# A change to a kernel

A Trainium2 kernel in raw Bass. Each change is traced through the code before it is run; then its result is given, and at the end why.

## The inputs

From the reference program:

~~~python
kernel_name = 'mk_flamingo_gated_d4_seqx_r8_67a261'
~~~

The reference program's inputs, by name, type and shape:

~~~text
x: float32 [8, 128, 128]
ctx_1024: float32 [8, 128, 128]
fside_BxSxS2_0: float32 [8, 128, 128]
mask_BxSxS2_ik1: int32 [8, 128, 128]
g_xattn: float32 [4]
g_ffn: float32 [4]
L0_xattn_igate_w: float32 [8, 384]
L0_xattn_igate_b: float32 [8]
L0_xattn_fgate_w: float32 [8, 384]
L0_xattn_fgate_b: float32 [8]
L0_xattn_ln_scale: float32 [128]
L0_ffn_Wr: float32 [8, 128]
L0_ffn_br: float32 [8]
L0_ffn_W1: float32 [8, 512, 128]
L0_ffn_b1: float32 [8, 512]
L0_ffn_W2: float32 [8, 128, 512]
L0_ffn_b2: float32 [8, 128]
L1_xattn_wq_w: float32 [128, 128]
L1_xattn_wq_b: float32 [128]
L1_xattn_wk_w: float32 [128, 128]
L1_xattn_wk_b: float32 [128]
L1_xattn_wv_w: float32 [128, 128]
L1_xattn_wv_b: float32 [128]
L1_xattn_dense_w: float32 [128, 128]
L1_xattn_dense_b: float32 [128]
L1_ffn_packed_weight: int32 [4096]
L1_ffn_weight_scale: float32 [1]
L1_ffn_bias: float32 [128]
L2_xattn_wq_k: float32 [128, 128]
L2_xattn_wq_b: float32 [128]
L2_xattn_wk_k: float32 [128, 128]
L2_xattn_wk_b: float32 [128]
L2_xattn_wv_k: float32 [128, 128]
L2_xattn_wv_b: float32 [128]
L2_xattn_wo_k: float32 [128, 128]
L2_xattn_wo_b: float32 [128]
L2_ffn_gate_w: float32 [64, 128]
L2_ffn_w_gate: float32 [64, 96, 128]
L2_ffn_w_up: float32 [64, 96, 128]
L2_ffn_w_down: float32 [64, 128, 96]
L3_xattn_wq: float32 [128, 128]
L3_xattn_wk: float32 [128, 128]
L3_xattn_wv: float32 [128, 128]
L3_xattn_wo: float32 [128, 128]
L3_xattn_rel_bias: float32 [32, 16]
L3_ffn_router_w: float32 [128, 8]
L3_ffn_gate_w: float32 [8, 128, 128]
L3_ffn_up_w: float32 [8, 128, 128]
L3_ffn_down_w: float32 [8, 128, 128]
L3_ffn_shared_gate_w: float32 [128, 256]
L3_ffn_shared_up_w: float32 [128, 256]
L3_ffn_shared_down_w: float32 [256, 128]
~~~

## The kernel

This version passes the check below. Parts that the changes do not touch are left out, as marked.

~~~python
from contextlib import ExitStack
import numpy as np
import concourse.bass as bass
from concourse import mybir
NB, S, D = 8, 128, 128
TOK = NB * S
HALF = TOK // 2
F0, E0 = 512, 8
F2, E2, K2 = 96, 64, 8
F3, E3 = 128, 8
H0, DH0 = 8, 16
NH, DH = 16, 8
CH0 = E0 * F0 // 128
CH2 = E2 * F2 // 128
CH3R = E3 * F3 // 128
CH3 = CH3R + 2
# ... lines 17 to 27 left out
def gated_mix_program(nc, t, out):
    fp32, fp16, bf16 = mybir.dt.float32, mybir.dt.float16, mybir.dt.bfloat16
# ... lines 30 to 32 left out
    with ctx:
# ... lines 34 to 36 left out
        def sem(name):
            if name not in sems:
                sems[name] = ctx.enter_context(nc.semaphore(name))
            return sems[name]
# ... lines 41 to 46 left out
        X = sb("X", [128, NB, D])
        XN = sb("XN", [128, NB, D])
        XH, XL = sb("XH", [128, NB, S], fp16), sb("XL", [128, NB, S], fp16)
        CF = sb("CF", [128, NB, S])
        CHI, CLO = sb("CHI", [128, NB, S], fp16), sb("CLO", [128, NB, S], fp16)
        WF = sb("WF", [128, W_ALL])
        WH, WL = sb("WH", [128, W_ALL], fp16), sb("WL", [128, W_ALL], fp16)
        BF = sb("BF", [4, D])
        BH, BL = sb("BH", [4, D], fp16), sb("BL", [4, D], fp16)
        BR = sb("BR", [128, E0])
        EYE, EYEH = sb("EYE", [128, 128]), sb("EYEH", [128, 128], fp16)
        JMC = sb("JMC", [128, 2])
        FLIP = sb("FLIP", [128, 128], fp16)
        G = sb("G", [128, 8])
        GF = sb("GF", [128, 8])
        LNS = sb("LNS", [128, D])
        LSG = sb("LSG", [128, D])
        FB1 = sb("FB1", [128, D])
        FB1G = sb("FB1G", [128, D])
# ... lines 66 to 70 left out
        B2F, B2H, B2L = sb("B2F", [E0, D]), sb("B2H", [E0, D], fp16), sb("B2L", [E0, D], fp16)
        GPT = sb("GPT", [128, NB, S])
        NMA, NMB = sb("NMA", [128, NB, S], fp16), sb("NMB", [128, NB, S], fp16)
        DGH, DGL = sb("DGH", [128, 128], fp16), sb("DGL", [128, 128], fp16)
        IOTA = sb("IOTA", [128, 8])
        CW = sb("CW", [128, NB, 128], fp16)
        CT = sb("CT", [128, TOK], fp16)
        WRH, WRL = sb("WRH", [128, 8, 128], fp16), sb("WRL", [128, 8, 128], fp16)
# ... lines 79 to 82 left out
        MB = sb("MB", [128, 2, 4, 128], fp16)
        MF = sb("MF", [128, 3, NH])
        QX = sb("QX", [128, 2, 4, S], fp16)
        REC = sb("REC", [128, 128])
        AT = sb("AT", [128, 2, S])
        ATH, ATL = sb("ATH", [128, 2, S], fp16), sb("ATL", [128, 2, S], fp16)
# ... lines 89 to 91 left out
        UF, DF = sb("UF", [128, 2, 256]), sb("DF", [128, 2, 128])
        UH, UL = sb("UH", [128, 2, 256], fp16), sb("UL", [128, 2, 256], fp16)
        DNH, DNL = sb("DNH", [128, 2, 128], fp16), sb("DNL", [128, 2, 128], fp16)
        SEL = sb("SEL", [128, 2, 128], fp16)
        SELE = sb("SELE", [128, E0, 128], fp16)
        PS = ctx.enter_context(nc.psum_tensor("PS", [128, 8 * 512], fp32))
        def bank(i, n=1):
            return PS[:, 512 * i:512 * (i + n)]
# ... lines 100 to 104 left out
        TLO = piece(6144, 2048, fp16).rearrange("p (e n) -> p e n", e=4)
        KU, QU = (piece(at, 4 * TOK, fp16).rearrange("p (g b s) -> p g b s", g=4, b=NB) for at in (8192, 10240))
        TBF = (piece(2048, 2048), piece(4096, 2048))
        TBH, TBL = (piece(at, 4096, fp16).rearrange("p (i n) -> p i n", i=2) for at in (12288, 14336))
        WG = piece(13440, 384).rearrange("p (c n) -> p c n", c=3)
        WGH, WGL = (piece(at, 256, fp16).rearrange("p (c g v n) -> p c g v n", c=2, g=2, v=2) for at in (13824, 13952))
        IG, FG, EG, LF, CS, AG, MG, NG = (piece(4352 + 128 * i, 128) for i in range(8))
        AGT, ENT = piece(5376, 128), piece(5504, 128)
        MGH, MT = piece(5632, 128, fp16), piece(5696, 128, fp16)
        MGL = piece(5760, 128, fp16)
# ... lines 115 to 118 left out
        SELC = sb("SELC", [128, NB * H0], fp16)
# ... lines 120 to 123 left out
        QSH, QSL = (piece(at, 2 * TOK, fp16).rearrange("p (j b s) -> p j b s", j=2, b=NB) for at in (5952, 6976))
# ... lines 125 to 132 left out
        LG, LE, LM, LK = (piece(at, NB * E2).rearrange("p (b e) -> p b e", b=NB) for at in (6144, 6656, 7168, 7680))
        M8 = sb("M8", [128, NB, 8])
        I8 = sb("I8", [128, NB, 8], u32)
        I8F = sb("I8F", [128, NB, 2])
        ZS = sb("ZS", [128, 4, NB])
        SG, TG, HF = (piece(at, 1024).rearrange("p (i n) -> p i n", i=2) for at in (1024, 2048, 3072))
        HHI, HLO = (piece(at, 2048, fp16).rearrange("p (u i n) -> p u i n", u=2, i=2) for at in (4096, 5120))
# ... lines 140 to 142 left out
        WB = [piece(at, 1024) for at in (8192, 9216)]
        SG1 = (SG, TG)
# ... lines 145 to 147 left out
        WT = sb("WT", [128, 128], fp16)
        WSC = sb("WSC", [128, 1])
        AMX = sb("AMX", [128, 4, NB])
        XS = piece(7168, NB * D).rearrange("p (b d) -> p b d", b=NB)
        XQ = piece(16384, NB * D, fp16).rearrange("p (b d) -> p b d", b=NB)
        XQT = sb("XQT", [128, NB, D], fp16)
# ... lines 154 to 157 left out
        def settled(eng, name):
            eng.sem_inc(sem("settled_" + name), 1)
# ... lines 160 to 187 left out
        def pool_zeros(pool, b):
            if b < 4:
                pool.memset(V32[:, 2 * b:2 * b + 2], 0.0).then_inc(sem("consts32"), 1)
            else:
                pool.memset((MB, CW, WRH, WRL)[b - 4][:], 0.0).then_inc(sem(("consts32", "consts", "consts_wr", "consts_wr")[b - 4]), 1)
        def context_act(act):
            act.wait_ge(sem("ld_ctxt"), 16)
            for i in range(2):
                h = slice(4 * i, 4 * i + 4)
                act.activation(CHI[:, h, :], CF[:, h, :], ACT.Copy).then_inc(sem("c_high"), 1)
        def values_act(act):
            act.wait_ge(sem("ld_ctok"), 16)
            act.wait_ge(sem("ones_vp"), 1)
            act.activation(VP.rearrange("p b h d -> p (b h) d")[:, :, 0:DH0],
                           CTOK.rearrange("p (n d) -> p n d", d=DH0), ACT.Copy).then_inc(sem("v_in"), 1)
# ... lines 203 to 227 left out
        def late_dve(dve, k):
# ... lines 229 to 238 left out
            if k == 1:
                dve.tensor_copy(WH[:, 812:W_ALL], WF[:, 812:W_ALL]).then_inc(sem("w_high"), 1)
                dve.wait_ge(sem("w_high"), 2)
                for wq in WQ:
                    dve.tensor_scalar(WH[:, wq], WF[:, wq], DH ** -0.5, None, ALU.mult).then_inc(sem("w_high"), 1)
            if k == 2:
                dve.wait_ge(sem("ld_late"), 16 * len(LATE))
                dve.wait_ge(sem("ld_late"), 16 * len(LATE))
                for a in range(2):
                    dve.tensor_scalar(BQK[:, a, 0, :], BQK[:, a, 0, :], DH ** -0.5, None, ALU.mult).then_inc(sem("scaled"), 1)
                dve.wait_ge(sem("scaled"), 2)
                for i in range(2):
                    dve.tensor_scalar(LOB[:, :, i, :], BQK[:, :, i, :], LOM[:, i:i + 1], None, ALU.mult).then_inc(sem("lob"), 1)
            if k == 3:
                dve.tensor_scalar(DGH[:], EYE[:], MASK_HI, None, ALU.mult).then_inc(sem("eyes"), 1)
                dve.tensor_scalar(DGL[:], EYE[:], MASK_LO, None, ALU.mult).then_inc(sem("eyes"), 1)
                dve.wait_ge(sem("ld_late"), 16 * len(LATE))
                dve.tensor_scalar(FB1G[:], FB1[:], G[:, 5:6], None, ALU.mult).then_inc(sem("fb1_gained"), 1)
            if k in (4, 5):
                dve.wait_ge(sem("ld_late"), 16 * len(LATE))
                dve.tensor_scalar((NMA, NMB)[k - 4][:].rearrange("p b s -> p (b s)"), MI[:, k - 4, :], -MASK_UNIT, MASK_UNIT,
                                  ALU.mult, ALU.add).then_inc(sem("eyes"), 1)
# ... lines 261 to 264 left out
            if k == 6:
                unpack_dve(dve)
                dve.wait_ge(sem("w_low"), 4)
                for wq in WQ:
                    dve.scalar_tensor_tensor(WL[:, wq], WF[:, wq], DH ** -0.5, WH[:, wq], ALU.mult, ALU.subtract)\
# ... lines 270 to 276 left out
        def ln_mean(dve, k, b, s):
            dve.wait_ge(sem("ln_stat"), NB * k + b + 1)
            if not (isinstance(b, int) and s == b):
# ... lines 280 to 286 left out
        def ln_apply(eng, k, b, s, to, src=X):
            eng.wait_ge(sem("ln_rstd"), NB * k + b + 1)
            eng.tensor_scalar(XN[:, to, :], src[:, b, :], MV[:, s, 0:1], RSTD[:, s:s + 1],
                              ALU.subtract, ALU.mult).then_inc(sem("ln_xn"), 1)
        def norm_dve(dve, k, between=None):
# ... lines 292 to 297 left out
            for b in range(NB):
                ln_apply(dve, k, b, b, b)
# ... lines 300 to 308 left out
        def half_apply_dve(dve, k, i):
            for b in range(4 * i, 4 * i + 4):
                ln_apply(dve, k, b, b, b)
# ... lines 312 to 327 left out
        def turn_act(act, j, halves=(0, 1), at=(0, 1)):
            for i in halves:
                act.wait_ge(sem("xt_turned"), NB * j + 4 * (i + 1))
                act.activation(XH[:, 4 * i:4 * i + 4, :].rearrange("p b s -> p (b s)"), bank(at[i]), ACT.Copy)\
# ... lines 332 to 343 left out
        def turn_one_act(act, j, b):
            act.wait_ge(sem("xt_turned"), NB * j + b + 1)
            act.activation(XH[:, b, :], bank(7)[:, 128:256], ACT.Copy).then_inc(sem("xt_high"), 1)
# ... lines 347 to 387 left out
        def gates_dve(dve):
# ... lines 389 to 400 left out
            dve.tensor_tensor_scan(CS, ONE[:], LF, 0.0, ALU.mult, ALU.add).then_inc(sem("g_rows"), 1)
# ... lines 402 to 409 left out
            dve.scalar_tensor_tensor(MT, MGH, NEGB[:, 0:1], MG, ALU.mult, ALU.add).then_inc(sem("g_max"), 1)
# ... lines 411 to 415 left out
        def queries_dve(dve):
            dve.wait_ge(sem("ld_jmc"), 16)
            dve.wait_ge(sem("xt_low"), NB)
            for dst, src in ((QSH, XH), (QSL, XL)):
                for j in range(2):
                    dve.tensor_scalar(dst[:, j], src[:], JMC[:, j:j + 1], None, ALU.mult).then_inc(sem("q_heads"), 1)
# ... lines 422 to 428 left out
        def columns_act(act):
            act.wait_ge(sem("ag_turned"), 1)
            act.activation(AGT, bank(7)[:, 0:128], ACT.Copy).then_inc(sem("ag_columns"), 1)
# ... lines 432 to 475 left out
        def weigh_dve(dve, n):
# ... lines 477 to 481 left out
            dve.tensor_tensor(CM[n % 3].rearrange("p (i s) -> p i s", i=2),
                              bank(2 + 2 * w, 2).rearrange("p (i s) -> p i s", i=2)[:, :, 0:256],
                              DM[n % 4].rearrange("p (i s) -> p i s", i=2), ALU.mult).then_inc(sem("m_c"), 1)
# ... lines 485 to 496 left out
        def out_act(act, b):
# ... lines 498 to 500 left out
            act.activation(OT[:, b % 2].rearrange("p w s -> p (w s)"), bank(6)[:, 0:256], ACT.Copy).then_inc(sem("m_out"), 1)
# ... lines 502 to 510 left out
        def heads_dve(dve, b):
# ... lines 512 to 527 left out
            dve.tensor_tensor(HH[:, u, :].rearrange("p (h d) -> p h d", h=H0), sums[:, :, 0:DH0], along(NRM[:, u, :], DH0),
                              ALU.mult).then_inc(sem("m_heads"), 1)
# ... lines 530 to 540 left out
            dve.scalar_tensor_tensor(HA[:, u, :], HH[:, u, :], HMV[:, u, 0:1], LSG[:], ALU.subtract, ALU.mult)\
                .then_inc(sem("h_scaled"), 1)
        def heads_pool(pool, b):
# ... lines 544 to 550 left out
            pool.tensor_tensor(HA[:, u, :], HA[:, u, :], HRS[:, u:u + 1].to_broadcast([128, D]), ALU.mult)\
# ... lines 552 to 558 left out
        def next_pool(pool, b):
            ln_rstd(pool, 1, b, b)
            pool.wait_ge(sem("ln_rstd"), NB + b + 1)
            pool.tensor_scalar(NMR[:, b:b + 1], MV[:, b, 0:1], -1.0, RSTD[:, b:b + 1], ALU.mult, ALU.mult)\
# ... lines 563 to 613 left out
        def mlstm_dve(dve):
            dve.wait_ge(sem("gains_done"), 1)
            dve.wait_ge(sem("ld_lns"), 16)
            dve.tensor_scalar(LSG[:], LNS[:], G[:, 0:1], None, ALU.mult).then_inc(sem("ln_scale"), 1)
# ... lines 618 to 629 left out
        def mlstm_pool(pool):
            pool.wait_ge(sem("n_exp"), 1)
            pool.tensor_scalar(ENT, ENT, 1e-6, None, ALU.add).then_inc(sem("n_eps"), 1)
            for b in range(NB):
                pool_zeros(pool, b)
                heads_pool(pool, b)
                if b >= 2:
                    next_pool(pool, b - 2)
# ... lines 638 to 644 stand in the diff
            logits = bank(2)[:, 0:NB * E].rearrange("p (b e) -> p b e", b=NB)
# ... lines 646 to 652 stand in the diff
                last = products(pe, logits[:, b, :], pairs)
# ... lines 654 to 660 stand in the diff
        def route_act(act, m):
            E = ROUTES[m][0]
# ... lines 663 to 672 stand in the diff
            steps = [0]
            def step(ins, wait=True):
                steps[0] += 1
# ... lines 676 to 682 stand in the diff
            if m == 0:
                dve.wait_ge(sem("ld_br"), 16)
                step(dve.tensor_tensor(lg, logits, over(BR[:], NB), ALU.add))
            else:
                step(dve.tensor_copy(lg, logits))
            for b in range(NB):
                step(dve.max(M8[:, b, :], LG[:, b, 0:E]), b == NB - 1)
            if m == 1:
                step(dve.tensor_tensor(le, lg, along(M8[:, :, 0], E), ALU.subtract))
                assert steps[0] == R_EXP[m]
                for b in range(NB):
                    step(dve.match_replace(LM[:, b, 0:E], M8[:, b, :], LG[:, b, 0:E], -3e38), b == NB - 1)
                step(dve.tensor_tensor(lk, lm, lg, ALU.not_equal))
                dve.wait_ge(sem("r_exp"), m)
                step(dve.tensor_reduce(ZS[:, 0, :], le, AX, ALU.add))
                step(dve.tensor_tensor(le, le, lk, ALU.mult))
                step(dve.tensor_reduce(ZS[:, 1, :], le, AX, ALU.add))
                step(dve.scalar_tensor_tensor(ZS[:, 2, :], ZS[:, 0, :], 1e-20, ZS[:, 1, :], ALU.mult, ALU.add))
# ... lines 701 to 711 stand in the diff
                    .then_inc(sem("r_weights"), 1)
                return
            step(dve.tensor_tensor(lk, over(IOTA[:], NB), along(I8F[:, :, 0], E), ALU.is_equal))
            step(dve.tensor_tensor(lg, over(IOTA[:], NB), along(I8F[:, :, 1], E), ALU.is_equal))
            step(dve.tensor_tensor(lk, lk, lg, ALU.add))
            dve.wait_ge(sem("r_exp"), m)
            step(dve.tensor_reduce(ZS[:, 0, :], le, AX, ALU.add))
# ... lines 719 to 725 stand in the diff
               dict(n=CH3, at=CH0 + CH2, gat=0, gated=True))
        def moe_sp(sp, m, c, u, first=False):
            M = MOE[m]
            a = M["at"] + c
            n = 256 if M["gated"] else 128
            if not first:
                sp.wait_ge(sem("e_up_ready"), 2 * a - 2)
            settled(sp, "sp")
            sp.dma_start(UF[:, u, 0:n], t[f"up{m}"][c]).then_inc(sem(f"e_up_in{u}"), 16)
            if not first:
                sp.wait_ge(sem("e_down_ready"), 2 * a - 2)
            settled(sp, "sp")
# ... lines 738 to 745 stand in the diff
            M = MOE[m]
            a, n = M["at"] + c, 256 if M["gated"] else 128
            if not first:
                if m == 0 or (isinstance(c, int) and c < 2):
                    pool.wait_ge(sem("e_gate"), 2 * a - 2)
                else:
                    pool.wait_ge(sem(f"e_up{m}"), 2 * c - 2)
                if m == 2 and isinstance(c, int) and c < 2:
                    pool.wait_ge(sem("e_up1"), 2 * CH2)
            pool.wait_ge(sem(f"e_up_in{u}"), 16 * (M["at"] // 2 + 1) + 16 * h)
# ... lines 756 to 760 left out
        def moe_pool_down(pool, m, c, u, h, first=False):
            M = MOE[m]
            a = M["at"] + c
            if not first:
                pool.wait_ge(sem("e_down"), 2 * a - 2)
            pool.wait_ge(sem(f"e_down_in{u}"), 16 * (M["at"] // 2 + 1) + 16 * h)
            settled(pool, "pool")
            pool.tensor_copy(DNH[:, u, :], DF[:, u, :]).then_inc(sem("e_down_ready"), 1)
            pool.wait_ge(sem("e_down_ready"), 2 * a + 1)
            pool.tensor_tensor(DNL[:, u, :], DF[:, u, :], DNH[:, u, :], ALU.subtract)\
                .then_inc(sem("e_down_ready"), 1)
        def moe_pe_up(pe, m, c, u, h, hf, first=False):
            M = MOE[m]
# ... lines 774 to 781 stand in the diff
            if M["gated"]:
                if m == 2 and not (isinstance(ga, int) and ga == 0):
                    pe.wait_ge(sem("e_gated"), 2 * ga + hf - 1)
                products(pe, bank(2 + hf), three(UH[:, u, 128:256], UL[:, u, 128:256], XHh[hf], XLh[hf]))\
# ... lines 786 to 793 stand in the diff
                pe.wait_ge(sem("e_own"), 2 * ex + hf - 1)
            if not first:
                settled(pe, "pe")
            pe.matmul(bank(4 + hf), SELE[:, ex, :] if first else SELE[:, bass.ds(ex, 1), :].rearrange("p o n -> p (o n)"),
                      CT[:, HALF * hf:HALF * hf + HALF], start=True, stop=True).then_inc(sem("e_owner"), 1)
        def moe_pe_down(pe, m, c, u, hf, start=False, stop=False, at=6, kept=None):
# ... lines 800 to 806 left out
        def moe_act_silu(act, m, c, u, hf, first=False):
            M = MOE[m]
            a = M["at"] + c
            act.wait_ge(sem("e_gate"), 2 * a + hf + 1)
            if M["gated"]:
                if not (isinstance(c, int) and c == 0):
                    act.wait_ge(sem("e_gated"), 2 * c + hf - 1)
                act.activation(SG[:, hf, :], bank(hf), ACT.Silu).then_inc(sem("e_act"), 1)
# ... lines 815 to 819 left out
        def moe1_act_silu(act, c, u):
            a = CH0 + c
            if not (isinstance(c, int) and c < 2):
# ... lines 823 to 827 left out
        def moe1_act(act):
            def step(c, u):
                if not (isinstance(c, int) and c == CH2 - 1):
                    moe1_act_silu(act, c + 1, 1 - u)
                if isinstance(c, int) and c == 0:
                    moe1_rows_act(act)
                for hf in range(2):
                    moe_act_high(act, 1, c, u, hf)
# ... lines 836 to 838 left out
            with act.Fori(1, CH2 // 2 - 1) as i:
                step(2 * i, 0)
                step(2 * i + 1, 1)
            step(CH2 - 2, 0)
            step(CH2 - 1, 1)
        def moe_act_high(act, m, c, u, hf, early=False):
            M = MOE[m]
            a = M["at"] + c
# ... lines 847 to 853 stand in the diff
                act.wait_ge(sem("e_down"), 2 * a - 4 + hf + 1)
            act.activation(HHI[:, u, hf, :], (bank(4 + hf), HF[:, hf, :])[m // 2] if m else RH[u][:, hf, :], ACT.Copy).then_inc(sem("e_high"), 1)
        def moe_dve_hidden(dve, m, c, u, hf):
            M = MOE[m]
            a, ga = M["at"] + c, M["gat"] + c
# ... lines 859 to 867 stand in the diff
            dve.wait_ge(sem("e_up1"), 2 * c + 2)
            dve.wait_ge(sem("e_low"), 2 * (CH0 + c))
            dst = HF.rearrange("p i n -> p (i n)") if isinstance(c, int) and c < 2 else bank(4, 2)
            dve.tensor_tensor(dst, SG1[u].rearrange("p i n -> p (i n)"), bank(2, 2), ALU.mult).then_inc(sem("w1_gated"), 1)
        def moe1_dve_weigh(dve, c, u, h):
            dve.wait_ge(sem("w1_gated"), c + 1)
            if isinstance(c, int) and c < 2:
                for hf in range(2):
                    dve.wait_ge(sem("w1_spread"), 2 * c + hf + 1)
                    dve.tensor_tensor(bank(4 + hf), HF[:, hf, :], bank(4 + hf), ALU.mult)\
# ... lines 878 to 880 left out
            for hf in range(2):
                dve.tensor_tensor(bank(4 + hf), bank(4 + hf), WB[u][:, HALF * hf:HALF * hf + HALF], ALU.mult)\
                    .then_inc(sem("w1_second" if hf else "w1_first"), 1)
        SPANS = (((0, 96, 0), (96, 128, 1)), ((0, 64, 1), (64, 128, 2)), ((0, 32, 2), (32, 128, 3)))
        def moe1_sp_up(sp, c, u, fresh=False):
# ... lines 886 to 889 left out
        def moe1_sp_down(sp, c, u, fresh=False):
# ... lines 891 to 894 left out
        def moe1_sp_weights(sp, c, ex, k):
            if not (isinstance(c, int) and c < 4):
                sp.wait_ge(sem("w1_first"), c - 1)
                sp.wait_ge(sem("w1_second"), c - 1)
            for lo, hi, j in SPANS[k % 3]:
                settled(sp, "sp")
                sp.dma_start(WB[k % 2][lo:hi, :], t["w1"][bass.ds(ex + j, 1), :].to_broadcast([hi - lo, TOK]))                    .then_inc(sem(f"w1_in{k % 2}"), 16)
        def moe1_sp(sp):
# ... lines 903 to 911 left out
            def step(c, ex, k, up=True, down=True):
                moe1_sp_weights(sp, c, ex, k)
                if up:
                    moe1_sp_up(sp, c + 2, k % 2)
                if down:
                    moe1_sp_down(sp, c, k % 2)
            for k in range(2, 6):
                step(k, 4 * (k // 3), k)
            with sp.Fori(1, CH2 // 6 - 1) as i:
# ... lines 921 to 925 left out
        def moe1_pool(pool):
# ... lines 927 to 929 left out
            def step(c, u, h, up=True, down=True):
                if up:
                    moe_pool_up(pool, 1, c + 2, u, h + 1)
                if down:
                    moe_pool_down(pool, 1, c + 1, 1 - u, h + u)
            step(0, 0, 0)
            step(1, 1, 0)
            with pool.Fori(1, CH2 // 2 - 1) as i:
# ... lines 938 to 956 left out
        def moe1_pe_up(pe, c, u):
            if not (isinstance(c, int) and c == 0):
# ... lines 959 to 961 left out
        def moe1_pe(pe):
            pe.wait_ge(sem("xt_low"), NB * MOE_TURN[1])
            def step(c, u, h):
                static = isinstance(c, int)
                moe1_pe_up(pe, c, u)
                if not (static and c == CH2 - 1):
                    moe1_pe_gate(pe, c + 1, 1 - u, h + u)
                if static and c == 0:
                    moe1_rows_pe(pe)
                if static and c < 2:
                    moe1_pe_select(pe, c)
                if not (static and c == 0):
                    for hf in range(2):
                        moe_pe_down(pe, 1, c - 1, 1 - u, hf, start=static and c == 1)
# ... lines 976 to 978 left out
            with pe.Fori(1, CH2 // 2 - 1) as i:
# ... lines 980 to 992 left out
        def moe1_rows_act(act):
            for i in range(2):
                act.wait_ge(sem("w1_turned"), i + 1)
                act.activation(WROWS[:, HALF * i:HALF * i + HALF], bank(4 + i)[0:E2, :], ACT.Copy).then_inc(sem("w1_rows"), 1)
        def moe_dve_low(dve, m, c, u, hf):
            a = MOE[m]["at"] + c
            dve.wait_ge(sem("e_high"), 2 * a + hf + 1)
            src = (RH[u][:, hf, :], bank(4 + hf), HF[:, hf, :])[m]
            dve.tensor_tensor(HLO[:, u, hf, :], src, HHI[:, u, hf, :], ALU.subtract).then_inc(sem("e_low"), 1)
        def moe_dve_own(dve, ex, hf, first=False):
            dve.wait_ge(sem("e_owner"), 2 * ex + hf + 1)
            if not (isinstance(ex, int) and ex == 0):
                dve.wait_ge(sem("e_kept"), 2 * ex + hf - 1)
            dve.tensor_copy(OWN[:, hf, :], bank(4 + hf)).then_inc(sem("e_own"), 1)
        def moe_dve_keep(dve, ex, hf, at):
            dve.wait_ge(sem("e_own"), 2 * ex + hf + 1)
            dve.wait_ge(sem("e_down"), 8 * ex + 7 + hf)
            settled(dve, "dve")
            dve.copy_predicated(YS[:, HALF * hf:HALF * hf + HALF], OWN[:, hf, :].bitcast(i32), bank(at + hf))\
# ... lines 1012 to 1020 stand in the diff
            for k in range(8):
                step(k, k % 2, k // 2, k // 4, k)
            with eng.Fori(1, E0 // 2) as i:
                for k in range(8):
                    step(8 * i + k, k % 2, 4 * i + k // 2, 2 * i + k // 4, k)
        OUT = (6, 2)
        def moe0_pe(pe):
            pe.wait_ge(sem("ld_late"), 16 * len(LATE))
            def step(c, u, h, ex, k):
                first = isinstance(c, int)
                if first and k == 2:
                    route_turn_pe(pe, 0)
                    pe.wait_ge(sem("r_ct"), 1)
                if k % 4 == 2:
                    for hf in range(2):
                        moe_pe_own(pe, ex, hf, first=first)
                for hf in range(2):
                    moe_pe_up(pe, 0, c, u, h, hf, first=first and c == 0)
                if not (first and c == 0):
                    for hf in range(2):
                        moe_pe_down(pe, 0, c - 1, 1 - u, hf, start=k % 4 == 1, stop=k % 4 == 0, at=OUT[(k + 7) // 4 % 2],
                                    kept=None if first or k % 4 != 1 else 2 * ex - 3)
# ... lines 1043 to 1047 left out
            for hf in range(2):
                products(pe, bank(4 + hf), [(b2, CT[0:E0, HALF * hf:HALF * hf + HALF]) for b2 in (B2H[:], B2L[:])])\
                    .then_inc(sem("e_bias"), 1)
        def moe0_act(act):
            act.wait_ge(sem("ld_late"), 16 * len(LATE))
            def step(c, u, h, ex, k):
                static = isinstance(c, int)
                if static and k == 2:
                    route_act(act, 0)
                for hf in range(2):
                    moe_act_silu(act, 0, c, u, hf, first=static and c < 2)
                    moe_act_high(act, 0, c, u, hf, early=static and c < 2)
            experts(act, step)
        def moe0_dve(dve):
            def step(c, u, h, ex, k):
                for hf in range(2):
                    moe_dve_low(dve, 0, c, u, hf)
                if isinstance(c, int):
                    late_dve(dve, k)
                if k % 4 in (1, 2) and not (isinstance(c, int) and k < 4):
                    moe_dve_keep(dve, ex - 1, k % 4 - 1, OUT[1 - k // 4])
                if k % 4 == 3:
                    for hf in range(2):
                        moe_dve_own(dve, ex, hf, first=isinstance(c, int))
# ... lines 1072 to 1079 left out
        def moe_loads(sp, m):
# ... lines 1081 to 1083 left out
            chunks(sp, m, lambda c, u, h: moe_sp(sp, m, c, u, first=m == 0 and isinstance(c, int)))
        def moe_pool(pool, m):
# ... lines 1086 to 1088 left out
            def step(c, u, h):
                fresh = m == 0 and isinstance(c, int)
                moe_pool_up(pool, m, c, u, h, first=fresh)
                moe_pool_down(pool, m, c, u, h, first=fresh)
            chunks(pool, m, step)
        def moe_pe(pe, m):
            n = MOE[m]["n"]
# ... lines 1096 to 1107 stand in the diff
            if m == 0:
                moe0_pe(pe)
                pe.wait_ge(sem("e_kept"), 2 * E0 - 2)
            else:
                chunks(pe, m, step)
                for hf in range(2):
                    moe_pe_down(pe, m, n - 1, 1, hf, stop=True)
# ... lines 1115 to 1125 left out
                    last = pe.transpose(bank(i)[:, 128 * (b % 4):128 * (b % 4) + 128], YS[:, 128 * b:128 * b + 128], EYE[:])
                last.then_inc(sem("y_turned"), 1)
        def moe_act(act, m):
            n = MOE[m]["n"]
            if m == 0:
                moe0_act(act)
                return
# ... lines 1133 to 1138 stand in the diff
                moe1_act(act)
            else:
                chunks(act, m, step)
            for i in range(2):
                act.wait_ge(sem("e_down"), 2 * (MOE[m]["at"] + n) - 1 + i)
                act.activation(YS[:, HALF * i:HALF * i + HALF], bank(6 + i), ACT.Copy).then_inc(sem("y_out"), 1)
        def moe_dve(dve, m):
            n = MOE[m]["n"]
            def step(c, u, h):
                if m == 1:
                    moe1_dve_gate(dve, c, u)
                    moe1_dve_weigh(dve, c, u, h)
                else:
                    for hf in range(2):
                        moe_dve_hidden(dve, m, c, u, hf)
                for hf in range(2):
                    moe_dve_low(dve, m, c, u, hf)
# ... lines 1156 to 1159 left out
        def moe_x_dve(dve, m, i):
# ... lines 1161 to 1163 left out
            dve.scalar_tensor_tensor(xs, bank(i), G[:, g:g + 1], xs, ALU.mult, ALU.add).then_inc(sem("x_moe"), 1)
# ... lines 1165 to 1180 left out
        def threefold(eng, a):
            if a:
                eng.wait_ge(sem("p_done"), PROJ * a)
            for dst, src in ((WRH, WH), (WRL, WL)):
                src = src[:, W_ATT[a]:W_ATT[a] + 256].rearrange("p (x d) -> p x d", d=DH)
                eng.tensor_copy(dst[:].rearrange("p w (j c d) -> p (w j) c d", j=4, c=4)[:, :, 0:3, :],
# ... lines 1187 to 1218 left out
        def proj_act(act, a, kind, e):
# ... lines 1220 to 1222 left out
            if c == "v":
# ... lines 1224 to 1227 left out
                act.activation(dst, bk.rearrange("p (x j d) -> p x j d", j=4, d=DH), ACT.Copy).then_inc(sem("p_v"), 1)
# ... lines 1229 to 1353 left out
        def att_max_split(dve, a, b, u):
# ... lines 1355 to 1360 left out
            dve.tensor_scalar(mb[:, :, :, 24], mf[0], 1.0 / MAX_UNITS[0], None, ALU.mult).then_inc(sem("a_msplit"), 1)
            dve.wait_ge(sem("a_msplit"), s(1))
            dve.scalar_tensor_tensor(mf[1], mb[:, :, :, 24], -MAX_UNITS[0], mf[0], ALU.mult, ALU.add).then_inc(sem("a_msplit"), 1)
            dve.wait_ge(sem("a_msplit"), s(2))
            dve.tensor_scalar(mb[:, :, :, 25], mf[1], 1.0 / MAX_UNITS[1], None, ALU.mult).then_inc(sem("a_msplit"), 1)
            dve.wait_ge(sem("a_msplit"), s(3))
            dve.scalar_tensor_tensor(mf[2], mb[:, :, :, 25], -MAX_UNITS[1], mf[1], ALU.mult, ALU.add).then_inc(sem("a_msplit"), 1)
            dve.wait_ge(sem("a_msplit"), s(4))
            dve.tensor_copy(mb[:, :, :, 26], mf[2]).then_inc(sem("a_msplit"), 1)
        def att_max_pe(pe, a, b, u):
# ... lines 1371 to 1379 left out
            for g in range(4):
                last = pe.transpose(bank(6).bitcast(fp16)[:, 128 * g:128 * g + 128], MB[:, u, g, :], EYEH[:])
            last.then_inc(sem("a_mt"), 1)
        def att_max_dve(dve, a, b, u):
# ... lines 1384 to 1387 left out
            dve.tensor_tensor(QX[:, u], bank(6).bitcast(fp16)[:, 0:512].rearrange("p (g s) -> p g s", g=4), QU[:, :, b, :], ALU.add)\
# ... lines 1389 to 1415 left out
        def att_group(pool, b, j):
            pool.wait_ge(sem("a_exp"), 4 * (NB + b) + j + 1)
            pool.tensor_tensor(PG[:, j, :].rearrange("p (g s) -> p g s", g=4),
                               PF[:, j, :].rearrange("p (g s) -> p g s", g=4), over(GPT[:, b, :], 4), ALU.mult)\
# ... lines 1420 to 1439 left out
        def att_norm(dve, a, b, u):
# ... lines 1441 to 1446 left out
            dve.tensor_tensor(AT[:, u, :], bank(4 + u)[:, 0:128], REC[:], ALU.mult).then_inc(sem("a_norm"), 1)
        def att_high(act, a, b, u):
# ... lines 1449 to 1452 left out
            act.activation(ATH[:, u, :], AT[:, u, :], ACT.Copy).then_inc(sem("a_at_hi"), 1)
        def att_low(eng, a, b, u):
            n = NB * a + b
            eng.wait_ge(sem("a_at_hi"), n + 1)
            if n >= 2:
                eng.wait_ge(sem("a_out"), n - 1)
            eng.tensor_tensor(ATL[:, u, :], AT[:, u, :], ATH[:, u, :], ALU.subtract).then_inc(sem("a_at_lo"), 1)
# ... lines 1460 to 1471 left out
        def att_x(dve, a, b, u):
            n = NB * a + b
            dve.wait_ge(sem("a_out"), n + 1)
            dve.scalar_tensor_tensor(X[:, b, :], bank(7)[:, 0:128], G[:, a + 1:a + 2], X[:, b, :], ALU.mult, ALU.add)\
# ... lines 1476 to 1543 left out
        def att_dve(dve, a):
            k, j = NEXT[a]
            own = a == 1
# ... lines 1547 to 1560 left out
            for b in range(NB):
# ... lines 1562 to 1565 left out
                if own and b >= 2:
# ... lines 1567 to 1581 left out
                if own and b >= 3:
                    ln_apply(dve, k, b - 3, b - 3, b - 3)
# ... lines 1584 to 1587 left out
            if own:
# ... lines 1589 to 1592 left out
            if a == 0:
                quant_x_dve(dve, 0)
            if own:
                ln_apply(dve, k, NB - 3, NB - 3, NB - 3)
            residual(NB - 2)
            if j:
                turn_one_dve(dve, j, NB - 3)
# ... lines 1600 to 1605 stand in the diff
                half_stats_dve(dve, NORM[1], 0)
# ... lines 1607 to 1613 stand in the diff
        def att_pool(pool, a):
            k = NEXT[a][0]
            for b in range(NB):
                u = b % 2
                if a == 1:
                    for j in range(4):
                        att_group(pool, b, j)
# ... lines 1621 to 1623 left out
                if b >= 2:
                    ln_rstd(pool, k, b - 2, b - 2)
                    ln_apply(pool, k, b - 2, b - 2, b - 2)
# ... lines 1627 to 1629 left out
                    att_low(pool, a, b - 1, 1 - u)
                if a == 0 and b == 0:
                    threefold(pool, 1)
                if a == 0 and 1 <= b < 7:
                    t5_pool(pool, 2 * b - 2)
                    t5_pool(pool, 2 * b - 1)
            if a != 1:
# ... lines 1637 to 1644 stand in the diff
            pe.matmul(bank(3)[0:NH, :], RB[:], OH[:].rearrange("k i n -> k (i n)"), start=True, stop=True)\
                .then_inc(sem("t5_values"), 1)
        def t5_act(act):
            act.wait_ge(sem("t5_values"), 1)
            act.activation(TV[:].rearrange("h i n -> h (i n)"), bank(3)[0:NH, :], ACT.Copy).then_inc(sem("t5_values"), 1)
        def t5_sp(sp):
            sp.wait_ge(sem("t5_values"), 2)
# ... lines 1652 to 1676 left out
        def quant_max_dve(dve, i):
# ... lines 1678 to 1685 left out
            dve.tensor_scalar(AMX[:, 3, h], AMX[:, 2, h], 127.0, None, ALU.mult).then_inc(sem("q_step"), 1)
        def quant_scale_dve(dve, i):
            h, at = HF4[i], 8 * i
            dve.wait_ge(sem("q_step"), at + 4)
            dve.tensor_tensor(XS[:, h, :], XN[:, h, :], along(AMX[:, 3, h], D), ALU.mult).then_inc(sem("q_step"), 1)
# ... lines 1691 to 1694 left out
        def quant_round_dve(dve, i):
# ... lines 1696 to 1700 left out
            dve.tensor_scalar(AMX[:, 1, h], AMX[:, 0, h], WSC[:, 0:1], G[:, 5:6], ALU.mult, ALU.mult)\
# ... lines 1702 to 1705 left out
        def quant_turn_pe(pe, i):
            pe.wait_ge(sem("q_rounded"), i + 1)
            for b in range(4):
                last = pe.transpose(bank(Q_TURN[i]).bitcast(fp16)[:, 128 * b:128 * b + 128], XQ[:, 4 * i + b, :], EYEH[:])
            last.then_inc(sem("q_turned"), 1)
        def quant_act(act, i):
            act.wait_ge(sem("q_turned"), i + 1)
            act.activation(XQT[:, HF4[i], :].rearrange("p b s -> p (b s)"), bank(Q_TURN[i]).bitcast(fp16)[:, 0:512], ACT.Copy)\
# ... lines 1714 to 1726 left out
        def quant_x_dve(dve, i):
            dve.wait_ge(sem("q_product"), i + 1)
            for b in range(4 * i, 4 * i + 4):
                dve.wait_ge(sem("x_biased"), b + 1)
                dve.scalar_tensor_tensor(X[:, b, :], bank(Q_PROD[i])[:, 128 * (b % 4):128 * (b % 4) + 128], AMX[:, 1, b:b + 1],
                                         X[:, b, :], ALU.mult, ALU.add).then_inc(sem("x_quant"), 1)
# ... lines 1733 to 1810 left out
        def _(pe):
# ... lines 1812 to 1818 left out
            head_pe(pe, 0)
            att_pe(pe, 0)
            head_pe(pe, 1)
            att_pe(pe, 1)
            route_pe(pe, 1)
            moe_pe(pe, 1)
# ... lines 1825 to 1831 stand in the diff
    exact = half // 2
    far = np.maximum(np.abs(distance), 1).astype(np.float32)
    large = exact + (np.log(far / np.float32(exact)) / np.float32(np.log(128 / exact)) * np.float32(half - exact)).astype(np.int32)
    return (distance > 0) * half + np.where(np.abs(distance) < exact, np.abs(distance), np.minimum(large, half - 1))
def _layout(i):
    f32, f16 = np.float32, np.float16
    a = {k: np.asarray(v) for k, v in i.items()}
# ... lines 1839 to 1841 left out
    r["ctok"] = a["ctx_1024"].transpose(1, 0, 2).reshape(S, NB * D)
    r["gpt"] = a["fside_BxSxS2_0"].transpose(2, 0, 1)
    m = a["mask_BxSxS2_ik1"]
    r["masks"] = np.stack([m.transpose(1, 0, 2).reshape(S, -1), m.transpose(2, 0, 1).reshape(S, -1)], axis=1)
    r["gains"] = np.broadcast_to(np.concatenate([a["g_xattn"], a["g_ffn"]]), (128, 8))
    r["lns"] = np.broadcast_to(a["L0_xattn_ln_scale"], (128, D))
    r["fb1"] = np.broadcast_to(a["L1_ffn_bias"], (128, D))
    wgate = np.zeros((D, 3, 2, 2, 4, 8), f32)
    for c in range(3):
        for g, name in enumerate("if"):
            w = a[f"L0_xattn_{name}gate_w"][:, D * c:D * c + D].T
            for v in range(2):
                wgate[:, c, g, v, v] = wgate[:, c, g, v, 2 + v] = w
    r["wgate"] = wgate.reshape(D, 3, 128)
# ... lines 1856 to 1860 left out
    r["wsmall"] = np.concatenate(packed, axis=1)
    r["brow"] = np.stack([a[f"L{l}_xattn_{w}_b"] for l, ws in ((1, ("wv", "dense")), (2, ("wv", "wo"))) for w in ws])
    r["br"] = np.broadcast_to(a["L0_ffn_br"], (128, E0))
    bqk = np.zeros((4, 4, DH, 3, 2, 4), f32)
    for l in range(2):
        for c, w in enumerate(("wq", "wk")):
            bqk[:, 0:3, :, l, c] = a[f"L{l + 1}_xattn_{w}_b"].reshape(4, 4, DH).transpose(1, 2, 0)[:, None]
    bqk[:, 3, 0, 0::2, 1] = 1
    bqk[:, 3, 0:3, 1, 1] = np.array(MAX_UNITS)[:, None]
    r["bqk"] = bqk.reshape(128, 3, 2, 4)
    r["gb"] = np.stack([np.tile(a[f"L0_xattn_{g}gate_b"], 16) for g in "if"], axis=1)
    r["b1"] = a["L0_ffn_b1"].reshape(CH0, 128).T
    r["b2"] = a["L0_ffn_b2"]
    r["rel"] = a["L3_xattn_rel_bias"]
    r["packed"] = a["L1_ffn_packed_weight"].reshape(32, 128).T
    r["wscale"] = np.broadcast_to(a["L1_ffn_weight_scale"], (128, 1))
    r["up0"] = a["L0_ffn_W1"].reshape(CH0, 128, D).transpose(0, 2, 1)
    r["down0"] = a["L0_ffn_W2"].transpose(0, 2, 1).reshape(CH0, 128, D)
# ... lines 1879 to 1887 stand in the diff
    r["flip"] = np.eye(128, dtype=f16)[::-1]
    r["lom"] = (p[:, None] % 32 // DH == np.array([2, 1])).astype(f32)
    r["one8"] = np.broadcast_to(np.arange(32) // DH == np.arange(4)[:, None], (128, 4, 32)).astype(f32)
    r["jmc"] = ((p[:, None] % 32) // DH0 == np.arange(2)).astype(f32) * f32(DH0 ** -0.5)
    r["caus"] = np.where(p[:, None] <= p, 0.0, 1e30).astype(f32)
    r["negb"] = -(p[:, None] % 32 >= 16).astype(f32)
    sel = np.zeros((4, 2, 2, H0, NB, H0), f16)
    for b in range(NB):
        for h in range(H0):
            sel[b % 4, :, b // 4, h, b, h] = 1
    r["selc"] = sel.reshape(128, NB * H0)
    i255 = np.arange(255) - 127
    oh = np.zeros((NBUCKET, 2, 256), f32)
    oh[_buckets(i255), 0, np.arange(255)] = 1
    oh[_buckets(-i255), 1, np.arange(255)] = 1
# ... lines 1903 to 1912 stand in the diff
    import concourse.bacc as bacc
    from concourse.bass_utils import run_bass_kernel_spmd
    nc = bacc.Bacc("TRN2", target_bir_lowering=False, num_devices=1)
    arrays, t = {}, {}
    for name, array in _layout(inputs).items():
        arrays["in_" + name] = array
# ... lines 1919 to 1921 left out
    out = nc.dram_tensor("out_0_dram", (128, NB, D), mybir.dt.float32, kind="ExternalOutput").ap()
    gated_mix_program(nc, t, out)
    got = run_bass_kernel_spmd(nc, [arrays], core_ids=[0]).results[0]["out_0_dram"]
    return np.ascontiguousarray(got.transpose(1, 0, 2))
~~~

## The check

Each version is built for the chip and then run in the instruction-level simulator with its race detector on. The run must end, and the outputs must be finite and agree with the reference within bounds. A version can fail by a data race, a semaphore race, a deadlock, NaN or inf, wrong values, a read of memory that it has not written, or a refusal by the build. The simulator fills memory that was never written with NaN and refuses most reads of bytes that still belong to an earlier tile.

## Change 1, to the kernel above

~~~diff
--- before.py
+++ after.py
@@ -638,7 +638,7 @@
             next_pool(pool, NB - 2)
             next_pool(pool, NB - 1)
         ROUTES = ((E0, W_R0), (E2, W_R2), (E3, W_R3))
-        R_EXP = (None, 1 + NB + 1, 1 + 2 * NB + 1)
+        R_EXP = (None, 1 + NB + 1, 1 + NB + 1)
         def route_pe(pe, m):
             E, w = ROUTES[m]
             ws = slice(w, w + E)
@@ -646,7 +646,7 @@
             if m == 0:
                 pe.wait_ge(sem("wr_split"), 2)
             pe.wait_ge(sem("xt_low"), NB * MOE_TURN[m])
-            if m == 1:
+            if m:
                 logits = bank(6)[:, 0:NB * E].rearrange("p (b e) -> p b e", b=NB)
             for b in range(NB):
                 pairs = [(XH[:, b, :], WH[:, ws]), (XL[:, b, :], WH[:, ws]), (XH[:, b, :], WL[:, ws])]
@@ -654,7 +654,7 @@
             last.then_inc(sem("r_logits"), 1)
         def route_turn_pe(pe, m):
             pe.wait_ge(sem("r_weights"), m // 2 + 1)
-            turned = bank(3).bitcast(fp16)
+            turned = bank((3, None, 4)[m]).bitcast(fp16)
             for b in range(NB):
                 last = pe.transpose(turned[:, 128 * b:128 * b + 128], CW[:, b, :], EYEH[:])
             last.then_inc(sem("r_turned"), 1)
@@ -663,10 +663,11 @@
             if m > 0:
                 act.wait_ge(sem(f"r{m}_step"), R_EXP[m])
                 act.activation(LE[:, :, 0:E], (LE if m == 1 else LM)[:, :, 0:E], ACT.Exp).then_inc(sem("r_exp"), 1)
-            if m == 1:
-                return
+            if m == 0:
+                route_turn_act(act, m)
+        def route_turn_act(act, m):
             act.wait_ge(sem("r_turned"), m // 2 + 1)
-            act.activation(CT[:], bank(3).bitcast(fp16), ACT.Copy).then_inc(sem("r_ct"), 1)
+            act.activation(CT[:], bank((3, None, 4)[m]).bitcast(fp16), ACT.Copy).then_inc(sem("r_ct"), 1)
         def route_dve(dve, m):
             E = ROUTES[m][0]
             logits = bank(2)[:, 0:NB * E].rearrange("p (b e) -> p b e", b=NB)
@@ -676,7 +677,7 @@
                 ins.then_inc(sem(f"r{m}_step"), 1)
                 if wait:
                     dve.wait_ge(sem(f"r{m}_step"), steps[0])
-            if m == 1:
+            if m:
                 logits = bank(6)[:, 0:NB * E].rearrange("p (b e) -> p b e", b=NB)
             dve.wait_ge(sem("r_logits"), m + 1)
             lg, lm, le, lk = LG[:, :, 0:E], LM[:, :, 0:E], LE[:, :, 0:E], LK[:, :, 0:E]
@@ -701,11 +702,11 @@
                 step(dve.reciprocal(ZS[:, 3, :], ZS[:, 2, :]))
                 dve.tensor_tensor(le, le, along(ZS[:, 3, :], E), ALU.mult).then_inc(sem("w1_weights"), 1)
                 return
-            for b in range(NB):
-                step(dve.max_index(I8[:, b, :], M8[:, b, :], LG[:, b, 0:E]), b == NB - 1)
             if m == 2:
                 step(dve.tensor_tensor(lm, lg, along(M8[:, :, 0], E), ALU.subtract))
                 assert steps[0] == R_EXP[m]
+            for b in range(NB):
+                step(dve.max_index(I8[:, b, :], M8[:, b, :], LG[:, b, 0:E]), b == NB - 1)
             step(dve.tensor_copy(I8F[:], I8[:, :, 0:2]))
             if m == 0:
                 dve.tensor_tensor(CW[:, :, 0:E], over(IOTA[:], NB), along(I8F[:, :, 0], E), ALU.is_equal)\
@@ -719,7 +720,6 @@
             step(dve.reciprocal(ZS[:, 1, :], ZS[:, 0, :]))
             step(dve.tensor_tensor(le, le, along(ZS[:, 1, :], E), ALU.mult))
             step(dve.tensor_tensor(le, le, lk, ALU.mult))
-            step(dve.memset(CW[:, :, E:E + 1], 1.0))
             step(dve.tensor_copy(CW[:, :, 0:E], le))
             dve.tensor_tensor(CW[:, :, 16:16 + E], le, CW[:, :, 0:E], ALU.subtract).then_inc(sem("r_weights"), 1)
         MOE = (dict(n=CH0, at=0, gat=0, gated=False), dict(n=CH2, at=CH0, gat=0, gated=True),
@@ -738,8 +738,10 @@
             sp.dma_start(DF[:, u, :], t[f"down{m}"][c]).then_inc(sem(f"e_down_in{u}"), 16)
             if m == 0:
                 return
-            if not (isinstance(c, int) and c < 2):
-                sp.wait_ge(sem("e_weight"), 2 * c - 2)
+            if isinstance(c, int) and c < 2:
+                return
+            if not (isinstance(c, int) and c < 4):
+                sp.wait_ge(sem("e_weight"), 2 * c - 6)
             settled(sp, "sp")
             sp.dma_start(SEL[:, u, :], t[f"sel{m}"][c]).then_inc(sem(f"e_sel_in{u}"), 16)
         def moe_pool_up(pool, m, c, u, h, first=False):
@@ -774,8 +776,6 @@
             a, ga = M["at"] + c, M["gat"] + c
             if hf == 0:
                 pe.wait_ge(sem("e_up_ready"), 2 * a + 2)
-                if m == 2:
-                    pe.wait_ge(sem(f"e_sel_in{u}"), 16 * (M["gat"] // 2 + 1) + 16 * h)
             if not first:
                 pe.wait_ge(sem("e_act"), 2 * a + hf - 1)
             products(pe, bank(hf), three(UH[:, u, 0:128], UL[:, u, 0:128], XHh[hf], XLh[hf])).then_inc(sem("e_gate"), 1)
@@ -786,8 +786,12 @@
                     .then_inc(sem("e_up2"), 1)
             if m < 2:
                 return
-            if not (isinstance(ga, int) and ga == 0):
-                pe.wait_ge(sem("e_hidden"), 2 * ga + hf - 1)
+            if isinstance(c, int) and c < 2:
+                return
+            if hf == 0:
+                pe.wait_ge(sem(f"e_sel_in{u}"), 16 * h)
+            if not (isinstance(c, int) and c == 2):
+                pe.wait_ge(sem("e_hidden"), 2 * c + hf - 5)
             products(pe, bank(4 + hf), [(SEL[:, u, :], CT[:, HALF * hf:HALF * hf + HALF])]).then_inc(sem("e_weight"), 1)
         def moe_pe_own(pe, ex, hf, first=False):
             if not (isinstance(ex, int) and ex == 0):
@@ -847,7 +851,10 @@
             if m == 1:
                 act.wait_ge(sem("w1_second" if hf else "w1_first"), c + 1)
             elif m == 2:
-                act.wait_ge(sem("e_hidden"), 2 * c + hf + 1)
+                if isinstance(c, int) and c < 2:
+                    act.wait_ge(sem("e_gated"), 2 * c + hf + 1)
+                else:
+                    act.wait_ge(sem("e_hidden"), 2 * c + hf - 3)
             else:
                 act.wait_ge(sem("e_act"), 2 * a + hf + 1)
             if not early:
@@ -859,9 +866,12 @@
             dve.wait_ge(sem("e_act"), 2 * a + hf + 1)
             dve.wait_ge(sem("e_low"), 2 * a + hf - 1)
             dve.wait_ge(sem("e_up2"), 2 * ga + hf + 1)
-            dve.tensor_tensor(TG[:, hf, :], SG[:, hf, :], bank(2 + hf), ALU.mult).then_inc(sem("e_gated"), 1)
+            alone = isinstance(c, int) and c < 2
+            dve.tensor_tensor((HF if alone else TG)[:, hf, :], SG[:, hf, :], bank(2 + hf), ALU.mult).then_inc(sem("e_gated"), 1)
+            if alone:
+                return
             dve.wait_ge(sem("e_gated"), 2 * ga + hf + 1)
-            dve.wait_ge(sem("e_weight"), 2 * ga + hf + 1)
+            dve.wait_ge(sem("e_weight"), 2 * c + hf - 3)
             dve.tensor_tensor(HF[:, hf, :], TG[:, hf, :], bank(4 + hf), ALU.mult).then_inc(sem("e_hidden"), 1)
         def moe1_dve_gate(dve, c, u):
             dve.wait_ge(sem("e_act"), 2 * (CH0 + c) + 2)
@@ -1012,9 +1022,9 @@
                 .then_inc(sem("e_kept"), 1)
         def chunks(eng, m, step):
             n = MOE[m]["n"]
-            step(0, 0, 0)
-            step(1, 1, 0)
-            with eng.Fori(0, n // 2 - 1) as i:
+            for c in range(4):
+                step(c, c % 2, c // 2)
+            with eng.Fori(1, n // 2 - 1) as i:
                 step(2 * i + 2, 0, i + 1)
                 step(2 * i + 3, 1, i + 1)
         def experts(eng, step):
@@ -1096,12 +1106,14 @@
             if m == 1:
                 moe1_pe(pe)
                 return
-            if m:
-                pe.wait_ge(sem("r_ct"), 2)
             pe.wait_ge(sem("xt_low"), NB * MOE_TURN[m])
             def step(c, u, h):
+                if isinstance(c, int) and c == 2:
+                    pe.wait_ge(sem("r_ct"), 2)
                 for hf in range(2):
                     moe_pe_up(pe, m, c, u, h, hf)
+                if isinstance(c, int) and c == 0:
+                    route_turn_pe(pe, 2)
                 if not (isinstance(c, int) and c == 0):
                     for hf in range(2):
                         moe_pe_down(pe, m, c - 1, 1 - u, hf, start=isinstance(c, int) and c == 1)
@@ -1133,6 +1145,8 @@
             def step(c, u, h):
                 for hf in range(2):
                     moe_act_silu(act, m, c, u, hf)
+                if isinstance(c, int) and c == 0:
+                    route_turn_act(act, 2)
                 for hf in range(2):
                     moe_act_high(act, m, c, u, hf)
             if m == 1:
@@ -1600,6 +1614,8 @@
             if own:
                 att_low(dve, a, NB - 1, 1)
                 ln_apply(dve, k, NB - 2, NB - 2, NB - 2)
+            if a == 2:
+                ln_apply(dve, k, NB - 2, NB - 2, NB - 2)
             residual(NB - 1)
             if a == 0:
                 ln_apply(dve, k, NB - 2, NB - 2, NB - 2)
@@ -1607,7 +1623,7 @@
                 ln_apply(dve, k, NB - 1, NB - 1, NB - 1)
             if j:
                 turn_one_dve(dve, j, NB - 2)
-            if own:
+            if a:
                 ln_apply(dve, k, NB - 1, NB - 1, NB - 1)
             if j:
                 turn_one_dve(dve, j, NB - 1)
@@ -1637,8 +1653,6 @@
                 att_low(pool, a, NB - 1, 1)
             for b in (NB - 2, NB - 1):
                 ln_rstd(pool, k, b, b)
-                if a == 2:
-                    ln_apply(pool, k, b, b, b)
         def t5_pe(pe):
             pe.wait_ge(sem("ld_late"), 16 * len(LATE))
             pe.wait_ge(sem("ld_late"), 16 * len(LATE))
@@ -1825,7 +1839,6 @@
             head_pe(pe, 2)
             att_pe(pe, 2)
             route_pe(pe, 2)
-            route_turn_pe(pe, 2)
             moe_pe(pe, 2)
 def _buckets(distance):
     half = NBUCKET // 2
@@ -1879,9 +1892,9 @@
     r["up1"] = np.concatenate([a[f"L2_ffn_{w}"].reshape(CH2, 128, D).transpose(0, 2, 1) for w in ("w_gate", "w_up")], axis=2)
     r["down1"] = a["L2_ffn_w_down"].transpose(0, 2, 1).reshape(CH2, 128, D)
     shared = [a[f"L3_ffn_shared_{w}_w"].reshape(D, 2, 128).transpose(1, 0, 2) for w in ("gate", "up")]
-    r["up2"] = np.concatenate([np.concatenate([a["L3_ffn_gate_w"], shared[0]]),
-                               np.concatenate([a["L3_ffn_up_w"], shared[1]])], axis=2)
-    r["down2"] = np.concatenate([a["L3_ffn_down_w"], a["L3_ffn_shared_down_w"].reshape(2, 128, D)])
+    r["up2"] = np.concatenate([np.concatenate([shared[0], a["L3_ffn_gate_w"]]),
+                               np.concatenate([shared[1], a["L3_ffn_up_w"]])], axis=2)
+    r["down2"] = np.concatenate([a["L3_ffn_shared_down_w"].reshape(2, 128, D), a["L3_ffn_down_w"]])
     p = np.arange(128)
     r["eye"] = np.eye(128, dtype=f32)
     r["sel1f"] = (np.arange(256).reshape(1, 2, 128) // F2 == np.arange(E2)[:, None, None]).astype(f32)
@@ -1903,10 +1916,8 @@
     r["onehot"] = oh
     r["sele"] = np.repeat(np.eye(128, E0, dtype=f16)[:, :, None], 128, axis=2)
     sel = np.zeros((CH3, 128, 128), f16)
-    for c in range(CH3):
-        sel[c, min(c, E3)] = 1
-        if c < E3:
-            sel[c, 16 + c] = 1
+    for ex in range(E3):
+        sel[2 + ex, ex] = sel[2 + ex, 16 + ex] = 1
     r["sel2"] = sel
     return {k: np.ascontiguousarray(v) for k, v in r.items()}
 def kernel(**inputs):
~~~

### Trace

1. The diff, in order.
- `R_EXP[2]` goes from 18 to 10. The logits of route 2 move from bank 2 to bank 6, and the turned weights of route 2 from bank 3 to bank 4.
- `route_turn_act` is split from `route_act`.
- In `route_dve` the subtract moves ahead of `max_index`, and the memset of CW column 8 goes.
- `moe_sp` loads no SEL for c<2, and its `e_weight` target changes.
- `moe_pe_up` skips the weight product for c<2. `moe_act_high` and `moe_dve_hidden` take HF straight from `e_gated` there.
- `chunks` makes four static steps (0 to 3) in place of two, and its Fori starts at 1.
- The PE turns CW inside chunk 0 and waits for `r_ct` at chunk 2; ACT does the matching copy.
- `att_dve` takes over the last two `ln_apply` of a=2 from the pool.
- Host arrays `up2`, `down2` and `sel2` are reordered: shared chunks first.

2. Route step count for m=2. The copy of the logits gives 1, the eight `max` give 9, the subtract gives 10, and `R_EXP[2]` = 1 + 8 + 1 = 10, so the assert holds. For m=1 nothing moves. `max_index` reads M8 and LG, which the subtract leaves alone; ACT exponentiates LM into LE, and neither is touched by `max_index`. `wait_ge(r_exp, 2)` still precedes the reduce of LE. The count closes.

3. CW column 8 without the memset: does any selector still read row 8? `sel2` now has ones only at rows ex and 16+ex with ex in 0..7. Row 8 is multiplied by zero. It holds zero from `pool_zeros` or an old finite value. That closes.

4. Counters of the m=2 experts. MOE[2]: n = 10, at = 32 + 48 = 80. PE chunk 2 gives the first `e_weight` (1 and 2). DVE at c=2 waits 2·2+0−3 = 1 and then 2; c=9, hf=1 waits 16, the total of 8 chunks times two halves. `e_hidden` is raised 1, 2 at c=2; ACT waits 1, 2 there; PE at c=3 waits 1, 2 before it writes bank 4+hf again. SP at c=4 waits `e_weight` 2, both halves of chunk 2, before it overwrites SEL slot 0. PE waits `e_sel_in0` 16·h: h=1 at c=2 gives 16, h=4 at c=8 gives 64. All agree.

5. HF for the two shared chunks: can chunk 1 overwrite HF while chunk 0 is read? DVE waits `e_low` 2a+hf−1 before the product, which at c=1 covers the low of chunk 0, and that low itself waited for `e_high`. ACT waits `e_gated` 2c+hf+1 before its read. Ordered.

6. Order of PE and ACT around the turn. PE: up chunk 0, then `r_weights`, transposes into bank 4, up chunk 1 (waits for `e_act` from ACT's chunk 0 silu), then `r_ct` at chunk 2. ACT: two silus, then `r_turned`, copy, then highs. DVE completes its route before hidden products. No cycle. Bank 4 is first reused at chunk 2, after `r_ct` 2. Bank 6 logits are read before `r_weights`, and the down product into bank 6 comes after PE's wait for that.

7. `chunks` has other callers. The printed one in `moe_loads` is `chunks(sp, m, lambda c, u, h: moe_sp(sp, m, c, u, first=m == 0 and isinstance(c, int)))`. Another in `moe_pool` is `fresh = m == 0 and isinstance(c, int)`. Both use "c is a Python int" to mean "slot never used". Before, c was an int only for 0 and 1. With the four static steps it is an int for 0, 1, 2 and 3. Does that remove a wait that m=0 needs?

8. SP by hand for m=0.
- c=0, u=0: DMA into `UF[:, 0, 0:128]`, increments `e_up_in0`; DMA into `DF[:, 0, :]`.
- c=1, u=1: slot 1.
- c=2, u=0: `first` is True, so `sp.wait_ge(sem("e_up_ready"), 2 * a - 2)` (value 2) is skipped. `settled(sp, "sp")` only increments a semaphore. The DMA of chunk 2 goes into `UF[:, 0, 0:128]` right behind chunk 0's.
- c=3 does the same to slot 1. At c=4 the index is a Fori expression and the wait returns.
- DF is treated the same way, its `e_down_ready` wait skipped.
Formerly chunk 2 came from the Fori and waited until the pool had raised `e_up_ready` to 2, after both reads of UF slot 0.

9. Does anything else order the two writes? They are on one queue, but the Trainium skill's DMA page says that two DMAs through the same engine are not ordered in their writes, and that the completion semaphore is the ordering available. No wait on `e_up_in0` stands on SP between them. The pool reads `UF[:, 0]` for chunk 0 after `e_up_in0` reaches 16, while the second DMA may be writing it. Write against write and read against write are both open. Lines 1081 to 1083 are left out, yet the lambda tests `m == 0` and `moe_sp` returns early for m=0, so this path serves m=0.

10. Pool for m=0, c=2: `moe_pool_down(first=True)` skips `e_down` 2a−2 = 2 and writes `DNH[:, 0, :]`, which PE reads for chunk 0's down product. `moe_pool_up(first=True)` skips `e_gate` 2 and rewrites the UH slot in the same way. This is a second open pair, Pool write against PE read. Since PE's chunk 0 down product comes only after ACT and DVE have worked, the pool can well be ahead.

11. Semaphore side: two DMAs in flight raise `e_up_in0`, so the pool's wait for 16 can be met by a mix of both. That is a semaphore race arising from the same missing wait, visible when the pool waits.

12. `att_dve` at a=2: `ln_apply` for blocks 6 and 7 waits `ln_rstd`, which the pool still computes; `ln_xn` keeps the same count. With `down2`, `up2` and `sel2` all shifted by two chunks the host data agree.

13. Weighing. The route and m=2 work closes. The widened meaning of "static" in `chunks` leaves the m=0 stream without its slot-reuse waits, on every schedule, since no printed line restores them. The overlapping DMA writes to UF come before any wait consumes the shared counter, so a data race is the expected first report, with a semaphore race as the nearest alternative and wrong values behind it.

Verdict before the run: it fails with a data race (chance of passing: 4 in 100).

### Result

The version failed with a data race.

~~~text
RaceCondition: Single-core race (core 0)
WRITE(UF) without proper synchronization with prior op WRITE(UF) that updates e_up_in0 to 16, but this WRITE only waited on e_up_in0 >= 0. Both are SDMA packets (numbered per (queue, engine) ring, over the whole run, in the order their producers registered them): prior is packets on HWDGE queue of SP (qSPDynamicHW) engines 0,1,2,3,4,5,6,7,8,9,10,11,12,13,14,15 (#27 on engine 0); current is packets on HWDGE queue of SP (qSPDynamicHW) engines 0,1,2,3,4,5,6,7,8,9,10,11,12,13,14,15 (#31 on engine 0): same ring (engine 0), but no packet from #27 up to (not including) #31 carries DMB or WB, and a bi [cut]
Prior Instruction I-80 :  SP DMACopy out=[dt.float32@UF_set:[[512, 128], [1, 128]]] in=[dt.float32@in_up0_set:[[128, 128], [1, 128]]] queue=qSPDynamicHW mode=Copy oob_is_err=True cce_op=AluOpType.bypass single_packet=False ant_dge_precooked=True  update:S[e_up_in0]+=16
Current Instruction I-88 :  SP DMACopy out=[dt.float32@UF_set:[[512, 128], [1, 128]]] in=[dt.float32@in_up0_set+32768:[[128, 128], [1, 128]]] queue=qSPDynamicHW mode=Copy oob_is_err=True cce_op=AluOpType.bypass single_packet=False ant_dge_precooked=True  update:S[e_up_in0]+=16
~~~

## Trying a fix

Step 8 found it. In the message, whose ring note is cut, I-80 is chunk 0's load of UF slot 0, raising `e_up_in0` to 16; I-88 is chunk 2's, source offset 32768 = 2·128·128, issued with `first` true. The pool's `fresh` in step 10 has the same slip.

~~~diff
--- before.py
+++ after.py
@@ -1092,5 +1092,5 @@
                 moe1_sp(sp)
                 return
-            chunks(sp, m, lambda c, u, h: moe_sp(sp, m, c, u, first=m == 0 and isinstance(c, int)))
+            chunks(sp, m, lambda c, u, h: moe_sp(sp, m, c, u, first=m == 0 and isinstance(c, int) and c < 2))
         def moe_pool(pool, m):
             if m == 1:
@@ -1098,5 +1098,5 @@
                 return
             def step(c, u, h):
-                fresh = m == 0 and isinstance(c, int)
+                fresh = m == 0 and isinstance(c, int) and c < 2
                 moe_pool_up(pool, m, c, u, h, first=fresh)
                 moe_pool_down(pool, m, c, u, h, first=fresh)
~~~

With `c < 2`, SP waits at chunk 2 for `e_up_ready` 2 and `e_down_ready` 2, and the pool for `e_gate` 2 and `e_down` 2, as the former Fori did. The four static steps stay for route 2, so no count changes. The risk lies behind the first fault: the expert work of m=2 now starts before its route ends, in banks and pieces whose earlier uses are partly left out. The printed waits close there. Chance of passing: 84 in 100.

The patched version passed the check.

The run confirms that the two `c < 2` tests together close the reported race. It did not try either line alone, so the pool's line is not proven needed, and the patched version was not run on a chip. The patch cures the fault: it restores the slot-reuse waits that stack 0 had before the change, and the change stays whole. The `if not first:` lines of the callees would be another place.

## Why change 1 failed

The rule comes from the message (the write waited only on `e_up_in0 >= 0`) and from the Trainium skill's DMA page: writes of DMAs on one engine and queue are not ordered, and the completion semaphore orders them. Before the change these lines were safe because the third chunk came from the Fori, whose index is no Python integer. A chip could be harmed too: the writes may land in either order, and the pool may split chunk 2 as chunk 0.

The trace in hindsight. The forecast was right. Steps 7 to 9 decided it. The claim in step 8 that `e_up_ready` 2 follows "both reads of UF slot 0" rests on left-out lines of `moe_pool_up`; the printed down half has that shape. Step 10's second fault is likely real but was not run alone; the patched version restores the pool's waits as well. Step 11's shared semaphore also goes with the restored wait on SP. The patched version keeps the rerouted m=2 work, and the simulator found no fault in it; steps 6 and 12 rest in part on left-out lines.

To carry over. When a shared loop helper gets more unrolled Python-integer steps, check every caller that uses `isinstance(c, int)` to mean that a buffer slot is fresh, and recount which slot-reuse waits the added steps skip.
